# Gated graph layer, LSTM variant, batch-normed graph layer and top-2 expert layer

A Trainium2 kernel in raw Bass, and a series of changes to it. Each change is traced through the code, then its result is given.

One core keeps the activations in `rows` as 64 tiles of 128 rows and runs four residual sublayers over them: a gated graph layer, a 256-step recurrence, a graph layer with two batch norms, and a mixture of eight experts routed to two. Each sublayer starts with `bn_stats`, `row_stats` and `normalise`, the last split between the vector and scalar engines; in the first, second and fourth the tensor engine transposes the result into PSUM banks 4 to 7 and both engines copy it to `cols`. The engines run separate streams, partly Python-unrolled and partly in `Fori` loops, ordered against one another only by named semaphores that count up and are never reset. Many dependent vector instructions are held apart by `link`, which puts an increment of `dch` on an instruction and waits for the running count in `chain[0]`; its `times` argument is the number of trips when that instruction sits inside a `Fori`. The recurrence passes each time step from the tensor to the scalar to the vector engine and back through `z_ig`, `z_o`, `t_ig`, `t_o`, `c_new`, `t_c` and `h_done`.

## The inputs

The reference program's inputs, by name, type and shape:

~~~text
x: float32 [32, 256, 128]
adj: float32 [256, 256]
L0_gnn_bias_in: float32 [256, 128]
L0_gnn_bias_out: float32 [256, 128]
L0_gnn_gate_w_in: float32 [128, 1]
L0_gnn_gate_b_in: float32 [256, 1]
L0_gnn_gate_w_out: float32 [128, 1]
L0_gnn_gate_b_out: float32 [256, 1]
L0_gnn_loop_gate: float32 [128, 1]
L0_ffn_U_i: float32 [128, 128]
L0_ffn_V_i: float32 [128, 128]
L0_ffn_b_i: float32 [128]
L0_ffn_U_f: float32 [128, 128]
L0_ffn_V_f: float32 [128, 128]
L0_ffn_b_f: float32 [128]
L0_ffn_U_c: float32 [128, 128]
L0_ffn_V_c: float32 [128, 128]
L0_ffn_b_c: float32 [128]
L0_ffn_U_o: float32 [128, 128]
L0_ffn_V_o: float32 [128, 128]
L0_ffn_b_o: float32 [128]
L1_gnn_W1: float32 [256, 128]
L1_gnn_b1: float32 [256]
L1_gnn_g1: float32 [256]
L1_gnn_be1: float32 [256]
L1_gnn_W2: float32 [128, 256]
L1_gnn_b2: float32 [128]
L1_gnn_g2: float32 [128]
L1_gnn_be2: float32 [128]
L1_ffn_Wg: float32 [128, 8]
L1_ffn_bg: float32 [8]
L1_ffn_W1: float32 [8, 128, 512]
L1_ffn_b1: float32 [8, 512]
L1_ffn_W2: float32 [8, 512, 128]
L1_ffn_b2: float32 [8, 128]
~~~

## The kernel

This version passes the check below.

~~~python
from contextlib import ExitStack
import concourse.bass as bass
from concourse import mybir
F32 = mybir.dt.float32
I32 = mybir.dt.int32
ALU = mybir.AluOpType
ACT = mybir.ActivationFunctionType
AX = mybir.AxisListType
B, N, D = 32, 256, 128
P = 128
C = N // P
TILES = C * B
Q = 4
GROUPS = TILES // Q
BANK = Q * P
H1 = 256
HC = H1 // P
E, F = 8, 512
J = F // P
GATES = 3
STEPS = BANK // B
BLOCKS = N // STEPS
EPS = 1e-5
RSQRT_MAGIC = float(0x5F3759DF)
NEWTON = 3
def peeled(eng, n, body):
    body(0)
    if n > 1:
        with eng.Fori(1, n) as i:
            body(i)
def build(nc, x, adj, bias_in, bias_out, gate_w_in, gate_b_in, gate_w_out, gate_b_out, loop_gate,
          U_i, V_i, b_i, U_c, V_c, b_c, U_o, V_o, b_o, W1, b1, g1, be1, W2, b2, g2, be2,
          Wg, bg, mW1, mb1, mW2, mb2, out):
    x_v = x.rearrange("b (c p) d -> p c b d", p=P)
    out_v = out.rearrange("b (c p) d -> p c b d", p=P)
    ctx = ExitStack()
    with ctx:
        def sb(name, shape, dt=F32):
            return ctx.enter_context(nc.sbuf_tensor(name, shape, dt))
        def sem(name):
            return ctx.enter_context(nc.semaphore(name))
        rows = sb("rows", [P, TILES, D])
        nrm = sb("nrm", [P, TILES, D])
        cols = sb("cols", [P, TILES * P])
        hid = sb("hid", [P, HC * TILES * P])
        hs = hid[:, 0:(N + 1) * B].rearrange("p (t b) -> p t b", b=B)
        h1 = hid[:, :].rearrange("p (c r) -> p c r", c=HC)
        w1e = hid[:, 0:E * F].rearrange("p (e f) -> p e f", e=E)
        w2e = hid[:, E * F:2 * E * F].rearrange("p (e j d) -> p e j d", e=E, j=J)
        b2diag = hid[:, 2 * E * F:2 * E * F + 16 * P].rearrange("p (k d) -> p k d", k=16)
        routeT = hid[:, 2 * E * F + 16 * P:2 * E * F + 20 * P].rearrange("p (k t) -> p k t", k=4)
        hbuf_at = 2 * E * F + 20 * P
        hbuf = hid[:, hbuf_at:hbuf_at + 2 * J * BANK].rearrange("p (u j t) -> p u j t", u=2, j=J)
        ident = sb("ident", [P, P])
        ones = sb("ones", [1, BANK])
        a_rows = sb("a_rows", [P, C, N])
        s_rows = sb("s_rows", [P, C, N])
        a_T = sb("a_T", [P, C, N])
        ah_T = sb("ah_T", [P, C, N])
        bin_sb = sb("bin_sb", [P, C, D])
        bout_sb = sb("bout_sb", [P, C, D])
        gw = sb("gw", [P, 3])
        gb = sb("gb", [P, 2, C])
        gbh = sb("gbh", [P, 2, C])
        gates = sb("gates", [P, 4, TILES])
        U = sb("U", [P, GATES, P])
        V = sb("V", [P, GATES, P])
        bl = sb("bl", [1, GATES * P])
        w_in = sb("w_in", [P, 4, P])
        w_T = sb("w_T", [P, 4, P])
        bn1 = sb("bn1", [P, 3, HC])
        bn2 = sb("bn2", [P, 3])
        mb1_rows = sb("mb1_rows", [E * J, P])
        mb1_T = sb("mb1_T", [P, E * J])
        wg_sb = sb("wg_sb", [P, E])
        bg_sb = sb("bg_sb", [P, E])
        stats = sb("stats", [P, TILES, 6])
        bst = sb("bst", [P, HC + 1, GROUPS, 6])
        tmp = sb("tmp", [P, 4, TILES])
        rstd = sb("rstd", [P, TILES])
        nmr = sb("nmr", [P, TILES])
        small = sb("small", [P, 16])
        mv = sb("mv", [P, HC + 1, 2])
        bsc = sb("bsc", [P, HC + 1])
        bsh = sb("bsh", [P, HC + 1])
        work = sb("work", [P, 2, Q, D])
        T = sb("T", [P, 3, B])
        hc = sb("hc", [P, B])
        ig = sb("ig", [P, B])
        cell = sb("cell", [P, B])
        tc = sb("tc", [P, B])
        logit = sb("logit", [P, TILES, E])
        m1 = sb("m1", [P, TILES])
        m2 = sb("m2", [P, TILES])
        pos = sb("pos", [P, E])
        ps = ctx.enter_context(nc.psum_tensor("ps", [P, 8, BANK], F32))
        route = nrm[:, 0:4, :].rearrange("p a b -> p (a b)").rearrange("p (g e) -> p g e", e=E)
        mk = [nrm[:, 4 + 4 * k:8 + 4 * k, :].rearrange("p a b -> p (a b)").rearrange(
            "p (g e) -> p g e", e=E) for k in range(3)]
        ld_x = [sem(f"ld_x{n}") for n in range(8)]
        ld_adj = sem("ld_adj")
        ld_gnn = sem("ld_gnn")
        ld_lstm = sem("ld_lstm")
        ld_bn = sem("ld_bn")
        ld_small = sem("ld_small")
        ld_moe = sem("ld_moe")
        ld_diag = sem("ld_diag")
        zero_done = sem("zero_done")
        ident_done = sem("ident_done")
        consts = sem("consts")
        dch = sem("dch")
        prep_T = sem("prep_T")
        prep_used = sem("prep_used")
        s_scaled = sem("s_scaled")
        half_bias = sem("half_bias")
        stat_done = [sem(f"stat_done{n}") for n in range(4)]
        nrm_v = [sem(f"nrm_v{n}") for n in range(4)]
        nrm_s = [sem(f"nrm_s{n}") for n in range(4)]
        tp = [sem(f"tp{n}") for n in range(5)]
        tp_v = [sem(f"tp_v{n}") for n in range(5)]
        tp_s = [sem(f"tp_s{n}") for n in range(5)]
        gate_ps = sem("gate_ps")
        gate_th = sem("gate_th")
        gate_done = sem("gate_done")
        agg = sem("agg")
        agg_used = sem("agg_used")
        s1_act = sem("s1_act")
        s1_free = sem("s1_free")
        mixed = sem("mixed")
        mstep = sem("mstep")
        lstm_w = sem("lstm_w")
        first_in = sem("first_in")
        z_ig = sem("z_ig")
        z_o = sem("z_o")
        t_ig = sem("t_ig")
        t_o = sem("t_o")
        t_c = sem("t_c")
        c_done = sem("c_done")
        c_new = sem("c_new")
        h_done = sem("h_done")
        x2_done = sem("x2_done")
        ga_v = sem("ga_v")
        ga_s = sem("ga_s")
        ga = sem("ga")
        hp = sem("hp")
        hp_ev = sem("hp_ev")
        bn1_done = sem("bn1_done")
        relu_done = sem("relu_done")
        op = sem("op")
        op_ev = sem("op_ev")
        bn2_done = sem("bn2_done")
        y_v = sem("y_v")
        y_s = sem("y_s")
        x3_done = sem("x3_done")
        lg = sem("lg")
        lg_exp = sem("lg_exp")
        lg_dif = sem("lg_dif")
        route_done = sem("route_done")
        rT = sem("rT")
        rT_ev = sem("rT_ev")
        b2_ps = sem("b2_ps")
        b2_added = sem("b2_added")
        up = sem("up")
        gelu = sem("gelu")
        down = sem("down")
        accd = sem("accd")
        stored = sem("stored")
        block = ctx.enter_context(nc.Block())
        @block.sync
        def _(sp):
            for n in range(8):
                c, b0 = n // 4, 8 * (n % 4)
                sp.dma_start(rows[:, c * B + b0:c * B + b0 + 8, :],
                             x_v[:, c, b0:b0 + 8, :]).then_inc(ld_x[n], 16)
            sp.wait_ge(op, GROUPS)
            sp.wait_ge(zero_done, 1)
            for e in range(E):
                sp.dma_start(w1e[:, e, :], mW1[e]).then_inc(ld_moe, 16)
            for e in range(E):
                sp.dma_start(w2e[:, e, :, :],
                             mW2[e].rearrange("(j p) d -> p j d", p=P)).then_inc(ld_moe, 16)
            for k in range(16):
                sp.dma_start(b2diag[E * k:E * k + E, k, :], mb2).then_inc(ld_diag, 16)
            for q in range(GROUPS):
                sp.wait_ge(accd, E * (q + 1))
                c, b0 = q // 8, Q * (q % 8)
                sp.dma_start(out_v[:, c, b0:b0 + Q, :],
                             rows[:, Q * q:Q * q + Q, :]).then_inc(stored, 16)
            sp.wait_ge(stored, 16 * GROUPS)
        @block.gpsimd
        def _(pool):
            nc.gpsimd.memset(ident[:, :], 0.0).then_inc(consts, 1)
            nc.gpsimd.memset(ones[:, :], 1.0).then_inc(consts, 1)
            nc.gpsimd.memset(hs[:, 0, :], 0.0).then_inc(consts, 1)
            nc.gpsimd.memset(cell[:, :], 0.0).then_inc(consts, 1)
            nc.gpsimd.iota(pos[:, :], [[-1, E]], base=E, channel_multiplier=0,
                           allow_small_or_imprecise_dtypes=True).then_inc(consts, 1)
            pool.wait_ge(consts, 1)
            nc.gpsimd.affine_select(out=ident[:, :], in_=ident[:, :], compare_op=ALU.not_equal, fill=1.0,
                                    base=0, pattern=[[-1, P]], channel_multiplier=1).then_inc(ident_done, 1)
            pool.wait_ge(op, GROUPS)
            nc.gpsimd.memset(b2diag[:, :, :], 0.0).then_inc(zero_done, 1)
        def cols_view(c, i, by_time):
            if not by_time:
                return cols[:, bass.ds(BANK * i + 8 * c * BANK, BANK)]
            v = cols[:, :].rearrange("p (t b) -> p b t", b=B)
            return v[:, bass.ds(Q * i, Q), c * P:(c + 1) * P]
        @block.scalar
        def _(act):
            act.dma_start(a_rows[:, :, :], adj.rearrange("(c p) m -> p c m", p=P)).then_inc(ld_adj, 16)
            for k, w in enumerate((gate_w_in, gate_w_out, loop_gate)):
                act.dma_start(gw[:, k:k + 1], w).then_inc(ld_gnn, 16)
            for k, w in enumerate((gate_b_in, gate_b_out)):
                act.dma_start(gb[:, k, :], w.rearrange("(c p) a -> p (c a)", p=P),
                              allow_slow_non_contiguous=True).then_inc(ld_gnn, 16)
            act.dma_start(bin_sb[:, :, :], bias_in.rearrange("(c p) d -> p c d", p=P)).then_inc(ld_gnn, 16)
            act.dma_start(bout_sb[:, :, :], bias_out.rearrange("(c p) d -> p c d", p=P)).then_inc(ld_gnn, 16)
            for k, (u, v, b) in enumerate(((U_i, V_i, b_i), (U_c, V_c, b_c), (U_o, V_o, b_o))):
                act.dma_start(U[:, k, :], u).then_inc(ld_lstm, 16)
                act.dma_start(V[:, k, :], v).then_inc(ld_lstm, 16)
                act.dma_start(bl[0:1, k * P:(k + 1) * P],
                              b.rearrange("(a n) -> a n", a=1)).then_inc(ld_lstm, 16)
            act.dma_start(w_in[:, 0:2, :], W1.rearrange("(c p) d -> p c d", p=P)).then_inc(ld_bn, 16)
            act.dma_start(w_in[:, 2:4, :], W2.rearrange("o (c h) -> o c h", h=P)).then_inc(ld_bn, 16)
            act.dma_start(mb1_rows[:, :], mb1.rearrange("e (j p) -> (e j) p", p=P)).then_inc(ld_bn, 16)
            for k, v in enumerate((b1, g1, be1)):
                act.dma_start(bn1[:, k, :], v.rearrange("(c p) -> p c", p=P),
                              allow_slow_non_contiguous=True).then_inc(ld_small, 16)
            for k, v in enumerate((b2, g2, be2)):
                act.dma_start(bn2[:, k:k + 1], v.rearrange("(p a) -> p a", a=1)).then_inc(ld_small, 16)
            act.dma_start(wg_sb[:, :], Wg).then_inc(ld_small, 16)
            act.dma_start(bg_sb[:, :], bg.rearrange("(a n) -> a n", a=1).to_broadcast([P, E])).then_inc(ld_small, 16)
            def normalise(n):
                act.wait_ge(stat_done[n], 1)
                with act.Fori(0, GROUPS // 2) as i:
                    for u in range(Q):
                        g = 2 * Q * i + Q + u
                        last = nc.scalar.activation(
                            nrm[:, bass.ds(g, 1), :], rows[:, bass.ds(g, 1), :], ACT.Identity,
                            bias=nmr[:, bass.ds(g, 1)], scale=rstd[:, bass.ds(g, 1)])
                    last.then_inc(nrm_s[n], 1)
            def copy_out(n, by_time=False):
                for c in range(C):
                    with act.Fori(0, 2) as i:
                        for u in (1, 3):
                            act.wait_ge(tp[n], 8 * c + 4 * i + (u + 1))
                            nc.scalar.copy(cols_view(c, 4 * i + u, by_time), ps[:, 4 + u, :] if not by_time
                                           else ps[:, 4 + u, :].rearrange("p (b t) -> p b t", b=Q)
                                           ).then_inc(tp_s[n], 1)
            normalise(0)
            copy_out(0)
            act.wait_ge(gate_ps, 1)
            act.wait_ge(half_bias, 1)
            lgates = ps[:, 0, 0:3 * TILES].rearrange("p (g k) -> p k g", k=3)
            for k in range(3):
                for c in range(C):
                    last = nc.scalar.activation(
                        gates[:, k, c * B:(c + 1) * B], lgates[:, k, c * B:(c + 1) * B], ACT.Tanh,
                        scale=0.5, bias=gbh[:, k, c:c + 1] if k < 2 else 0.0)
            last.then_inc(gate_th, 1)
            act.wait_ge(gate_done, 1)
            for c in range(C):
                def scaled_bias(i):
                    for u in range(2):
                        if c or not isinstance(i, int):
                            act.wait_ge(s1_free, 8 * c + 2 * i + (u - 1))
                        for t in range(Q):
                            g = c * B + 2 * Q * i + (Q * u + t)
                            last = nc.scalar.activation(work[:, u, t, :], bout_sb[:, c, :], ACT.Identity,
                                                        scale=gates[:, 1, bass.ds(g, 1)])
                        last.then_inc(s1_act, 1)
                peeled(act, 4, scaled_bias)
            normalise(1)
            copy_out(1, by_time=True)
            def steps(i, base=0):
                for s in range(2 * STEPS):
                    bank = 3 * (s // STEPS)
                    col = (s % STEPS) * B
                    t = 2 * STEPS * i + s
                    act.wait_ge(z_ig, t + 1)
                    nc.scalar.activation(T[:, 0:2, :], ps[:, bank:bank + 2, col:col + B],
                                         ACT.Tanh).then_inc(t_ig, 1)
                    act.wait_ge(z_o, t + 1)
                    nc.scalar.activation(T[:, 2, :], ps[:, bank + 2, col:col + B],
                                         ACT.Tanh).then_inc(t_o, 1)
                    act.wait_ge(c_new, t + 1)
                    nc.scalar.activation(tc[:, :], cell[:, :], ACT.Tanh, scale=0.5).then_inc(t_c, 1)
            with act.Fori(0, BLOCKS // 2) as i:
                steps(i)
            normalise(2)
            with act.Fori(0, 4) as i:
                for u in (1, 3):
                    act.wait_ge(ga, 4 * i + (u + 1))
                    nc.scalar.copy(cols[:, bass.ds(BANK * 4 * i + BANK * u, BANK)],
                                   ps[:, 4 + u, :]).then_inc(ga_s, 1)
            act.wait_ge(ld_small, 128)
            def hidden(i):
                for k in range(HC):
                    act.wait_ge(hp, HC * i + (k + 1))
                    nc.scalar.activation(h1[:, k, bass.ds(BANK * i, BANK)], ps[:, k, :], ACT.Identity,
                                         bias=bn1[:, 0, k:k + 1]).then_inc(hp_ev, 1)
            with act.Fori(0, GROUPS) as i:
                hidden(i)
            act.wait_ge(bn1_done, 1)
            with act.Fori(0, GROUPS) as i:
                for k in range(HC):
                    v = h1[:, k, bass.ds(BANK * i, BANK)]
                    nc.scalar.activation(v, v, ACT.Relu, bias=bsh[:, k:k + 1],
                                         scale=bsc[:, k:k + 1]).then_inc(relu_done, 1)
            act.wait_ge(bn2_done, 1)
            with act.Fori(0, GROUPS // 2) as i:
                v = cols[:, bass.ds(2 * BANK * i + BANK, BANK)]
                nc.scalar.activation(v, v, ACT.Identity, bias=bsh[:, HC:HC + 1],
                                     scale=bsc[:, HC:HC + 1]).then_inc(y_s, 1)
            normalise(3)
            copy_out(3)
            act.wait_ge(lg_dif, 1)
            nc.scalar.activation(m2[:, :], m2[:, :], ACT.Exp).then_inc(lg_exp, 1)
            def experts(q):
                for e in range(E):
                    u = e % 2
                    if not (isinstance(q, int) and e < 2):
                        act.wait_ge(down, E * q + (e - 1))
                    for j in range(J):
                        act.wait_ge(up, E * J * q + (J * e + j + 1))
                        nc.scalar.activation(hbuf[:, u, j, :], ps[:, j, :], ACT.Gelu,
                                             bias=mb1_T[:, J * e + j:J * e + j + 1]).then_inc(gelu, 1)
            peeled(act, GROUPS, experts)
        @block.vector
        def _(dve):
            chain = [0]
            def link(ins, times=1):
                chain[0] += times
                ins.then_inc(dch, 1)
                dve.wait_ge(dch, chain[0])
            def rsqrt(y, v, t):
                link(nc.vector.tensor_scalar(t.bitcast(I32), v.bitcast(I32), 1, None,
                                             ALU.logical_shift_right))
                link(nc.vector.tensor_scalar(y.bitcast(I32), t.bitcast(I32), -1.0, RSQRT_MAGIC,
                                             ALU.mult, ALU.add))
                for _ in range(NEWTON):
                    link(nc.vector.scalar_tensor_tensor(out=t, in0=y, scalar=-0.5, in1=y,
                                                        op0=ALU.mult, op1=ALU.mult))
                    link(nc.vector.tensor_tensor(t, t, v, ALU.mult))
                    link(nc.vector.scalar_tensor_tensor(out=y, in0=t, scalar=1.5, in1=y,
                                                        op0=ALU.add, op1=ALU.mult))
            def row_stats(n):
                me, qe = stats[:, :, 1], stats[:, :, 2]
                mo, qo = stats[:, :, 4], stats[:, :, 5]
                link(nc.vector.tensor_tensor(tmp[:, 0, :], me, mo, ALU.subtract))
                link(nc.vector.tensor_tensor(tmp[:, 1, :], qe, qo, ALU.add))
                link(nc.vector.tensor_tensor(tmp[:, 0, :], tmp[:, 0, :], tmp[:, 0, :], ALU.mult))
                link(nc.vector.tensor_scalar(tmp[:, 1, :], tmp[:, 1, :], 1.0 / D, EPS, ALU.mult, ALU.add))
                link(nc.vector.scalar_tensor_tensor(out=tmp[:, 2, :], in0=tmp[:, 0, :], scalar=0.25,
                                                    in1=tmp[:, 1, :], op0=ALU.mult, op1=ALU.add))
                link(nc.vector.tensor_tensor(tmp[:, 3, :], me, mo, ALU.add))
                rsqrt(rstd[:, :], tmp[:, 2, :], tmp[:, 0, :])
                nc.vector.scalar_tensor_tensor(out=nmr[:, :], in0=tmp[:, 3, :], scalar=-0.5,
                                               in1=rstd[:, :], op0=ALU.mult,
                                               op1=ALU.mult).then_inc(stat_done[n], 1)
                dve.wait_ge(stat_done[n], 1)
            def normalise(n):
                with dve.Fori(0, GROUPS // 2) as i:
                    for u in range(Q):
                        g = 2 * Q * i + u
                        last = nc.vector.tensor_scalar(
                            nrm[:, bass.ds(g, 1), :], rows[:, bass.ds(g, 1), :],
                            rstd[:, bass.ds(g, 1)], nmr[:, bass.ds(g, 1)], ALU.mult, ALU.add)
                    last.then_inc(nrm_v[n], 1)
            def copy_out(n, by_time=False):
                for c in range(C):
                    with dve.Fori(0, 2) as i:
                        for u in (0, 2):
                            dve.wait_ge(tp[n], 8 * c + 4 * i + (u + 1))
                            nc.vector.tensor_copy(cols_view(c, 4 * i + u, by_time),
                                                  ps[:, 4 + u, :] if not by_time
                                                  else ps[:, 4 + u, :].rearrange("p (b t) -> p b t", b=Q)
                                                  ).then_inc(tp_v[n], 1)
            def all_tiles_stats():
                with dve.Fori(0, TILES // 8) as i:
                    for u in range(8):
                        last = nc.vector.bn_stats(stats[:, bass.ds(8 * i + u, 1), :].rearrange("p a b -> p (a b)"),
                                                  rows[:, bass.ds(8 * i + u, 1), :].rearrange("p a b -> p (a b)"))
                return last
            for n in range(8):
                dve.wait_ge(ld_x[n], 16)
                for g in range(8 * n, 8 * n + 8):
                    last = nc.vector.bn_stats(stats[:, g, :], rows[:, g, :])
            link(last)
            row_stats(0)
            normalise(0)
            dve.wait_ge(prep_T, 1)
            link(nc.vector.tensor_copy(a_T[:, :, :].rearrange("p c n -> p (c n)"), ps[:, 0, :]))
            dve.wait_ge(prep_T, 2)
            link(nc.vector.tensor_copy(w_T[:, :, :].rearrange("p c n -> p (c n)"), ps[:, 1, :]))
            dve.wait_ge(prep_T, 3)
            nc.vector.tensor_copy(mb1_T[:, :], ps[:, 2, 0:E * J]).then_inc(prep_used, 1)
            dve.wait_ge(ident_done, 1)
            dve.wait_ge(ld_adj, 16)
            link(nc.vector.tensor_copy(s_rows[:, :, :], a_rows[:, :, :]))
            for c in range(C):
                v = s_rows[:, c, c * P:(c + 1) * P]
                link(nc.vector.tensor_tensor(v, v, ident[:, :], ALU.add))
            link(nc.vector.tensor_reduce(small[:, 0:2], s_rows[:, :, :], AX.X, ALU.add))
            link(nc.vector.tensor_reduce(small[:, 2:4], a_T[:, :, :], AX.X, ALU.add))
            for c in range(C):
                link(nc.vector.tensor_tensor(work[:, 0, c, :], a_rows[:, c, c * P:(c + 1) * P],
                                             ident[:, :], ALU.mult))
            link(nc.vector.tensor_reduce(small[:, 4:6], work[:, 0, 0:2, :], AX.X, ALU.add))
            link(nc.vector.tensor_tensor(small[:, 0:2], small[:, 0:2], small[:, 2:4], ALU.add))
            link(nc.vector.tensor_tensor(small[:, 0:2], small[:, 0:2], small[:, 4:6], ALU.subtract))
            rsqrt(small[:, 6:8], small[:, 0:2], small[:, 8:10])
            for c in range(C):
                last = nc.vector.tensor_scalar(s_rows[:, c, :], s_rows[:, c, :], small[:, 6 + c:7 + c],
                                               None, ALU.mult)
            last.then_inc(s_scaled, 1)
            copy_out(0)
            dve.wait_ge(prep_T, 4)
            for c in range(C):
                last = nc.vector.tensor_scalar(ah_T[:, c, :], ps[:, 3, c * N:(c + 1) * N],
                                               small[:, 6 + c:7 + c], None, ALU.mult)
            last.then_inc(prep_used, 1)
            dve.wait_ge(ld_lstm, 16 * 9)
            for k, half in enumerate((0.5, 1.0, 0.5)):
                nc.vector.tensor_scalar(U[:, k, :], U[:, k, :], half, None, ALU.mult)
                nc.vector.tensor_scalar(V[:, k, :], V[:, k, :], 0.5 * half, None, ALU.mult)
                last = nc.vector.tensor_scalar(bl[0:1, k * P:(k + 1) * P], bl[0:1, k * P:(k + 1) * P],
                                               half, None, ALU.mult)
            last.then_inc(lstm_w, 1)
            dve.wait_ge(ld_gnn, 16 * 7)
            nc.vector.tensor_scalar(gbh[:, :, :], gb[:, :, :], 0.5, None, ALU.mult).then_inc(half_bias, 1)
            dve.wait_ge(gate_th, 1)
            link(nc.vector.tensor_scalar(gates[:, 0:3, :], gates[:, 0:3, :], 0.5, 0.5, ALU.mult, ALU.add))
            nc.vector.tensor_tensor(gates[:, 3, :], gates[:, 0, :], gates[:, 1, :],
                                    ALU.add).then_inc(gate_done, 1)
            dve.wait_ge(gate_done, 1)
            for c in range(C):
                def messages(i):
                    for u in range(2):
                        at = 8 * c + 2 * i + u
                        dve.wait_ge(s1_act, at + 1)
                        w = [work[:, u, t, :] for t in range(Q)]
                        gs = [c * B + 2 * Q * i + (Q * u + t) for t in range(Q)]
                        for t in range(Q):
                            last = nc.vector.scalar_tensor_tensor(
                                out=w[t], in0=bin_sb[:, c, :], scalar=gates[:, 0, bass.ds(gs[t], 1)],
                                in1=w[t], op0=ALU.mult, op1=ALU.add)
                        last.then_inc(mstep, 1)
                        dve.wait_ge(mstep, 3 * at + 1)
                        for t in range(Q):
                            last = nc.vector.scalar_tensor_tensor(
                                out=w[t], in0=nrm[:, bass.ds(gs[t], 1), :].rearrange("p a b -> p (a b)"), scalar=gates[:, 2, bass.ds(gs[t], 1)],
                                in1=w[t], op0=ALU.mult, op1=ALU.add)
                        last.then_inc(mstep, 1)
                        dve.wait_ge(mstep, 3 * at + 2)
                        dve.wait_ge(agg, at + 1)
                        for t in range(Q):
                            last = nc.vector.scalar_tensor_tensor(
                                out=w[t], in0=ps[:, u, t * D:(t + 1) * D],
                                scalar=gates[:, 3, bass.ds(gs[t], 1)], in1=w[t], op0=ALU.mult, op1=ALU.add)
                        last.then_inc(mstep, 1)
                        dve.wait_ge(mstep, 3 * at + 3)
                        nc.vector.scalar_tensor_tensor(
                            out=rows[:, bass.ds(gs[0], Q), :], in0=work[:, u, :, :], scalar=0.0,
                            in1=rows[:, bass.ds(gs[0], Q), :], op0=ALU.max, op1=ALU.add).then_inc(s1_free, 1)
                with dve.Fori(0, 4) as i:
                    messages(i)
            dve.wait_ge(s1_free, GROUPS)
            link(all_tiles_stats(), TILES // 8)
            row_stats(1)
            normalise(1)
            copy_out(1, by_time=True)
            dve.wait_ge(consts, 5)
            def steps(i):
                for s in range(2 * STEPS):
                    t = 2 * STEPS * i + s
                    nc.vector.scalar_tensor_tensor(out=hc[:, :], in0=hs[:, bass.ds(t, 1), :].rearrange("p a b -> p (a b)"),
                                                   scalar=0.5, in1=cell[:, :], op0=ALU.mult,
                                                   op1=ALU.mult).then_inc(c_done, 1)
                    dve.wait_ge(t_ig, t + 1)
                    nc.vector.scalar_tensor_tensor(out=ig[:, :], in0=T[:, 0, :], scalar=1.0, in1=T[:, 1, :],
                                                   op0=ALU.add, op1=ALU.mult).then_inc(c_done, 1)
                    dve.wait_ge(c_done, 2 * t + 2)
                    nc.vector.tensor_tensor(cell[:, :], hc[:, :], ig[:, :], ALU.add).then_inc(c_new, 1)
                    dve.wait_ge(t_o, t + 1)
                    dve.wait_ge(t_c, t + 1)
                    nc.vector.scalar_tensor_tensor(out=hs[:, bass.ds(t + 1, 1), :].rearrange("p a b -> p (a b)"), in0=T[:, 2, :],
                                                   scalar=1.0, in1=tc[:, :], op0=ALU.add,
                                                   op1=ALU.mult).then_inc(h_done, 1)
                    dve.wait_ge(h_done, t + 1)
            with dve.Fori(0, BLOCKS // 2) as i:
                steps(i)
            with dve.Fori(0, GROUPS // 4) as i:
                for u in range(4):
                    dve.wait_ge(tp[2], 4 * i + (u + 1))
                    v = rows[:, bass.ds(4 * Q * i + Q * u, Q), :].rearrange("p a b -> p (a b)")
                    nc.vector.scalar_tensor_tensor(out=v, in0=ps[:, 4 + u, :], scalar=0.5, in1=v,
                                                   op0=ALU.mult, op1=ALU.add).then_inc(x2_done, 1)
            dve.wait_ge(x2_done, GROUPS)
            link(all_tiles_stats(), TILES // 8)
            row_stats(2)
            normalise(2)
            with dve.Fori(0, 4) as i:
                for u in (0, 2):
                    dve.wait_ge(ga, 4 * i + (u + 1))
                    nc.vector.tensor_copy(cols[:, bass.ds(BANK * 4 * i + BANK * u, BANK)],
                                          ps[:, 4 + u, :]).then_inc(ga_v, 1)
            with dve.Fori(0, GROUPS) as i:
                for k in range(HC):
                    dve.wait_ge(hp_ev, HC * i + (k + 1))
                    last = nc.vector.bn_stats(bst[:, k, bass.ds(i, 1), :].rearrange("p a b -> p (a b)"),
                                              h1[:, k, bass.ds(BANK * i, BANK)])
            link(last, GROUPS)
            def bn_finish(ks, gamma, beta, done):
                n = len(ks)
                k0 = ks[0]
                for k in ks:
                    last = nc.vector.bn_aggr(mv[:, k, :], bst[:, k, :, :].rearrange("p g s -> p (g s)"))
                link(last)
                link(nc.vector.tensor_scalar(small[:, 0:n], mv[:, k0:k0 + n, 1], EPS, None, ALU.add))
                rsqrt(small[:, 2:2 + n], small[:, 0:n], small[:, 4:4 + n])
                link(nc.vector.tensor_tensor(bsc[:, k0:k0 + n], small[:, 2:2 + n], gamma, ALU.mult))
                link(nc.vector.tensor_tensor(small[:, 0:n], mv[:, k0:k0 + n, 0], bsc[:, k0:k0 + n], ALU.mult))
                nc.vector.tensor_tensor(bsh[:, k0:k0 + n], beta, small[:, 0:n],
                                        ALU.subtract).then_inc(done, 1)
                dve.wait_ge(done, 1)
            dve.wait_ge(ld_small, 128)
            bn_finish([0, 1], bn1[:, 1, :], bn1[:, 2, :], bn1_done)
            with dve.Fori(0, GROUPS // 2) as i:
                for u in range(2):
                    dve.wait_ge(op, 2 * i + (u + 1))
                    v = cols[:, bass.ds(2 * BANK * i + BANK * u, BANK)]
                    nc.vector.tensor_scalar(v, ps[:, 2 + u, :], bn2[:, 0:1], None, ALU.add).then_inc(op_ev, 1)
                    dve.wait_ge(op_ev, 2 * i + (u + 1))
                    last = nc.vector.bn_stats(bst[:, HC, bass.ds(2 * i + u, 1), :].rearrange("p a b -> p (a b)"), v)
            link(last, GROUPS // 2)
            bn_finish([2], bn2[:, 1:2], bn2[:, 2:3], bn2_done)
            with dve.Fori(0, GROUPS // 2) as i:
                v = cols[:, bass.ds(2 * BANK * i, BANK)]
                nc.vector.tensor_scalar(v, v, bsc[:, HC:HC + 1], bsh[:, HC:HC + 1],
                                        ALU.mult, ALU.add).then_inc(y_v, 1)
            with dve.Fori(0, GROUPS // 4) as i:
                for u in range(4):
                    dve.wait_ge(tp[4], 4 * i + (u + 1))
                    v = rows[:, :, :].rearrange("p (c b) d -> p b c d", c=C)[:, bass.ds(8 * i + 2 * u, 2), :, :]
                    s = ps[:, 4 + u, :].rearrange("p (b c d) -> p b c d", b=2, c=C)
                    nc.vector.tensor_tensor(v, v, s, ALU.add).then_inc(x3_done, 1)
            dve.wait_ge(x3_done, GROUPS)
            link(all_tiles_stats(), TILES // 8)
            row_stats(3)
            normalise(3)
            copy_out(3)
            dve.wait_ge(lg, 1)
            lps = ps[:, 0, :].rearrange("p (g e) -> p g e", e=E)
            def over(v):
                return v.unsqueeze(2).to_broadcast([P, TILES, E])
            def each(v):
                return v.unsqueeze(1).to_broadcast([P, TILES, E])
            def first_of(mask, m, scratch):
                link(nc.vector.tensor_tensor(scratch, logit[:, :, :], over(m), ALU.is_equal))
                link(nc.vector.tensor_tensor(scratch, scratch, each(pos[:, :]), ALU.mult))
                link(nc.vector.tensor_reduce(tmp[:, 0, :], scratch, AX.X, ALU.max))
                link(nc.vector.tensor_tensor(mask, scratch, over(tmp[:, 0, :]), ALU.is_equal))
            dve.wait_ge(tp[3], GROUPS)
            link(nc.vector.tensor_tensor(logit[:, :, :], lps, each(bg_sb[:, :]), ALU.add))
            link(nc.vector.tensor_reduce(m1[:, :], logit[:, :, :], AX.X, ALU.max))
            first_of(mk[0], m1[:, :], mk[2])
            link(nc.vector.scalar_tensor_tensor(out=logit[:, :, :], in0=mk[0], scalar=-1e30,
                                                in1=logit[:, :, :], op0=ALU.mult, op1=ALU.add))
            link(nc.vector.tensor_reduce(m2[:, :], logit[:, :, :], AX.X, ALU.max))
            first_of(mk[1], m2[:, :], mk[2])
            nc.vector.tensor_tensor(m2[:, :], m2[:, :], m1[:, :], ALU.subtract).then_inc(lg_dif, 1)
            dve.wait_ge(lg_exp, 1)
            link(nc.vector.tensor_scalar(tmp[:, 0, :], m2[:, :], 1.0, None, ALU.add))
            link(nc.vector.reciprocal(tmp[:, 1, :], tmp[:, 0, :]))
            link(nc.vector.tensor_tensor(tmp[:, 2, :], tmp[:, 1, :], m2[:, :], ALU.mult))
            link(nc.vector.tensor_tensor(mk[0], mk[0], over(tmp[:, 1, :]), ALU.mult))
            link(nc.vector.tensor_tensor(mk[1], mk[1], over(tmp[:, 2, :]), ALU.mult))
            nc.vector.tensor_tensor(route, mk[0], mk[1], ALU.add).then_inc(route_done, 1)
            dve.wait_ge(rT, 1)
            nc.vector.tensor_copy(routeT[:, :, :].rearrange("p k t -> p (k t)"), ps[:, 1, :]).then_inc(rT_ev, 1)
            for q in range(GROUPS):
                dve.wait_ge(b2_ps, q + 1)
                v = rows[:, Q * q:Q * q + Q, :].rearrange("p a b -> p (a b)")
                nc.vector.tensor_tensor(v, v, ps[:, 2 + q % 2, :], ALU.add).then_inc(b2_added, 1)
            dve.wait_ge(b2_added, GROUPS)
            def experts(q):
                for e in range(E):
                    dve.wait_ge(down, E * q + (e + 1))
                    if e:
                        dve.wait_ge(accd, E * q + e)
                    for t in range(Q):
                        v = rows[:, bass.ds(Q * q + t, 1), :].rearrange("p a b -> p (a b)")
                        last = nc.vector.scalar_tensor_tensor(
                            out=v, in0=ps[:, 4 + e % 2, t * D:(t + 1) * D],
                            scalar=route[:, bass.ds(Q * q + t, 1), e:e + 1].rearrange("p a b -> p (a b)"), in1=v, op0=ALU.mult, op1=ALU.add)
                    last.then_inc(accd, 1)
            with dve.Fori(0, GROUPS) as q:
                experts(q)
        @block.tensor
        def _(pe):
            def transposes(n, source, ready):
                for q in range(GROUPS):
                    ready(q)
                    if q >= 4:
                        if q % 2 == 0:
                            pe.wait_ge(tp_v[n], (q - 4) // 2 + 1)
                        else:
                            pe.wait_ge(tp_s[n], (q - 5) // 2 + 1)
                    for t in range(Q):
                        last = nc.tensor.transpose(ps[:, 4 + q % 4, t * P:(t + 1) * P], source(q, t),
                                                   ident[:, :])
                    last.then_inc(tp[n], 1)
            def normalised(n):
                def ready(q):
                    pe.wait_ge(nrm_v[n] if q % 2 == 0 else nrm_s[n], q // 2 + 1)
                return ready
            pe.wait_ge(ident_done, 1)
            pe.wait_ge(ld_adj, 16)
            for cm in range(C):
                for cn in range(C):
                    last = nc.tensor.transpose(ps[:, 0, (cm * C + cn) * P:(cm * C + cn + 1) * P],
                                               a_rows[:, cn, cm * P:(cm + 1) * P], ident[:, :])
            last.then_inc(prep_T, 1)
            pe.wait_ge(ld_bn, 48)
            for k in range(4):
                last = nc.tensor.transpose(ps[:, 1, k * P:(k + 1) * P], w_in[:, k, :], ident[:, :])
            last.then_inc(prep_T, 1)
            nc.tensor.transpose(ps[:, 2, 0:E * J], mb1_rows[:, :], ident[0:E * J, 0:E * J]).then_inc(prep_T, 1)
            transposes(0, lambda q, t: nrm[:, Q * q + t, :], normalised(0))
            pe.wait_ge(s_scaled, 1)
            for cm in range(C):
                for cn in range(C):
                    last = nc.tensor.transpose(ps[:, 3, (cm * C + cn) * P:(cm * C + cn + 1) * P],
                                               s_rows[:, cn, cm * P:(cm + 1) * P], ident[:, :])
            last.then_inc(prep_T, 1)
            pe.wait_ge(ld_gnn, 16 * 7)
            pe.wait_ge(prep_used, 2)
            for g in range(TILES):
                if g % Q == 0:
                    q = g // Q
                    pe.wait_ge(tp_v[0] if q % 2 == 0 else tp_s[0], q // 2 + 1)
                last = nc.tensor.matmul(ps[:, 0, 3 * g:3 * g + 3], cols[:, g * P:(g + 1) * P], gw[:, :],
                                        start=True, stop=True)
            last.then_inc(gate_ps, 1)
            pe.wait_ge(gate_th, 1)
            for c in range(C):
                def aggregate(i):
                    for u in range(2):
                        if c or not isinstance(i, int):
                            pe.wait_ge(mstep, 24 * c + 6 * i + (3 * u - 3))
                        for cm in range(C):
                            last = nc.tensor.matmul(
                                ps[:, u, :], a_T[:, cm, c * P:(c + 1) * P],
                                nrm[:, bass.ds(cm * B + 2 * Q * i + Q * u, Q), :].rearrange("p a b -> p (a b)"),
                                start=(cm == 0), stop=(cm == C - 1))
                        last.then_inc(agg, 1)
                peeled(pe, 4, aggregate)
            transposes(1, lambda q, t: nrm[:, Q * q + t, :], normalised(1))
            def gate_inputs(blk, bank0, k, quarter):
                o = ps[:, bank0 + k, quarter * P:(quarter + 1) * P]
                nc.tensor.matmul(o, bl[0:1, k * P:(k + 1) * P], ones[0:1, 0:P], start=(quarter == 0),
                                 stop=True, skip_group_check=True)
                return nc.tensor.matmul(o, U[:, k, :], cols[:, bass.ds(blk * BANK + quarter * P, P)],
                                        start=False, stop=True, skip_group_check=True)
            pe.wait_ge(lstm_w, 1)
            pe.wait_ge(consts, 5)
            pe.wait_ge(tp_v[1], GROUPS // 2)
            pe.wait_ge(tp_s[1], GROUPS // 2)
            pe.wait_ge(s1_free, GROUPS)
            for k in range(GATES):
                for quarter in range(Q):
                    gate_inputs(0, 0, k, quarter)
            def steps(i, last_round):
                for s in range(2 * STEPS):
                    bank0 = 3 * (s // STEPS)
                    col = (s % STEPS) * B
                    if not (isinstance(i, int) and i == 0 and s == 0):
                        pe.wait_ge(h_done, 2 * STEPS * i + s)
                    h = hs[:, bass.ds(2 * STEPS * i + s, 1), :].rearrange("p a b -> p (a b)")
                    for k in range(GATES):
                        mm = nc.tensor.matmul(ps[:, bank0 + k, col:col + B], V[:, k, :], h,
                                              start=False, stop=True, skip_group_check=True)
                        if k:
                            mm.then_inc(z_ig if k == 1 else z_o, 1)
                    piece = s % STEPS
                    if piece < GATES * Q and not (last_round and s >= STEPS):
                        gate_inputs(2 * i + (s // STEPS + 1), 3 - bank0, piece // Q, piece % Q)
            steps(0, False)
            with pe.Fori(1, BLOCKS // 2 - 1) as i:
                steps(i, False)
            steps(BLOCKS // 2 - 1, True)
            pe.wait_ge(h_done, N)
            def bank_read(q):
                if q >= 4:
                    pe.wait_ge(x2_done, q - 3)
            for q in range(GROUPS):
                bank_read(q)
                for t in range(Q):
                    g = Q * q + t
                    c, b = g // B, g % B
                    last = nc.tensor.transpose(ps[:, 4 + q % 4, t * P:(t + 1) * P],
                                               hs[:, 1 + c * P:1 + (c + 1) * P, b], ident[:, :])
                last.then_inc(tp[2], 1)
            pe.wait_ge(nrm_v[2], GROUPS // 2)
            pe.wait_ge(nrm_s[2], GROUPS // 2)
            for q in range(GROUPS):
                if q >= 4:
                    pe.wait_ge(ga_v if q % 2 == 0 else ga_s, (q - 4) // 2 + 1)
                for t in range(2):
                    b = 2 * q + t
                    for cm in range(C):
                        last = nc.tensor.matmul(ps[:, 4 + q % 4, t * N:(t + 1) * N],
                                                nrm[:, cm * B + b, :], ah_T[:, cm, :],
                                                start=(cm == 0), stop=(cm == C - 1))
                last.then_inc(ga, 1)
            pe.wait_ge(ga_v, GROUPS // 2)
            pe.wait_ge(ga_s, GROUPS // 2)
            def hidden(i):
                for k in range(HC):
                    if not isinstance(i, int):
                        pe.wait_ge(hp_ev, HC * i + (k - 1))
                    nc.tensor.matmul(ps[:, k, :], w_T[:, k, :], cols[:, bass.ds(BANK * i, BANK)],
                                     start=True, stop=True).then_inc(hp, 1)
            peeled(pe, GROUPS, hidden)
            def output_layer(i):
                for u in range(2):
                    if not isinstance(i, int):
                        pe.wait_ge(op_ev, 2 * i + (u - 1))
                    for k in range(HC):
                        pe.wait_ge(relu_done, 4 * i + (2 * u + k + 1))
                        last = nc.tensor.matmul(ps[:, 2 + u, :], w_T[:, 2 + k, :],
                                                h1[:, k, bass.ds(2 * BANK * i + BANK * u, BANK)],
                                                start=(k == 0), stop=(k == HC - 1))
                    last.then_inc(op, 1)
            peeled(pe, GROUPS // 2, output_layer)
            for q in range(GROUPS):
                pe.wait_ge(y_v if q % 2 == 0 else y_s, q // 2 + 1)
                if q >= 4:
                    pe.wait_ge(x3_done, q - 3)
                for t in range(Q):
                    last = nc.tensor.transpose(ps[:, 4 + q % 4, t * P:(t + 1) * P],
                                               cols[:, (Q * q + t) * P:(Q * q + t + 1) * P], ident[:, :])
                last.then_inc(tp[4], 1)
            transposes(3, lambda q, t: nrm[:, Q * q + t, :], normalised(3))
            pe.wait_ge(ld_small, 128)
            for g in range(TILES):
                if g % Q == 0:
                    q = g // Q
                    pe.wait_ge(tp_v[3] if q % 2 == 0 else tp_s[3], q // 2 + 1)
                last = nc.tensor.matmul(ps[:, 0, E * g:E * g + E], cols[:, g * P:(g + 1) * P], wg_sb[:, :],
                                        start=True, stop=True)
            last.then_inc(lg, 1)
            pe.wait_ge(route_done, 1)
            for k in range(4):
                last = nc.tensor.transpose(ps[:, 1, k * P:(k + 1) * P],
                                           route[:, 16 * k:16 * k + 16, :].rearrange("p g e -> p (g e)"),
                                           ident[:, :])
            last.then_inc(rT, 1)
            pe.wait_ge(rT_ev, 1)
            pe.wait_ge(ld_diag, 256)
            for q in range(GROUPS):
                if q >= 2:
                    pe.wait_ge(b2_added, q - 1)
                k, a = q // 4, 4 * (q % 4)
                nc.tensor.matmul(ps[:, 2 + q % 2, :], routeT[:, k, :],
                                 b2diag[:, a:a + 4, :].rearrange("p k d -> p (k d)"),
                                 start=True, stop=True).then_inc(b2_ps, 1)
            pe.wait_ge(ld_moe, 16 * 2 * E)
            pe.wait_ge(b2_added, GROUPS)
            def up_projection(q, e, first):
                for j in range(J):
                    if not (first and e == 0):
                        pe.wait_ge(gelu, E * J * q + (J * e + j - J + 1))
                    nc.tensor.matmul(ps[:, j, :], w1e[:, e, j * P:(j + 1) * P],
                                     cols[:, bass.ds(BANK * q, BANK)], start=True, stop=True).then_inc(up, 1)
            def down_projection(q, e, first):
                pe.wait_ge(gelu, E * J * q + (J * e + J))
                if not (first and e < 2):
                    pe.wait_ge(accd, E * q + (e - 1))
                for t in range(Q):
                    for j in range(J):
                        last = nc.tensor.matmul(ps[:, 4 + e % 2, t * D:(t + 1) * D],
                                                hbuf[:, e % 2, j, t * P:(t + 1) * P], w2e[:, e, j, :],
                                                start=(j == 0), stop=(j == J - 1))
                last.then_inc(down, 1)
            def experts(q):
                first = isinstance(q, int)
                up_projection(q, 0, first)
                for e in range(E):
                    if e + 1 < E:
                        up_projection(q, e + 1, first)
                    down_projection(q, e, first)
            peeled(pe, GROUPS, experts)
_ARGS = {"x": "x", "adj": "adj"}
_ARGS |= {k: "L0_gnn_" + k for k in ("bias_in", "bias_out", "gate_w_in", "gate_b_in", "gate_w_out",
                                    "gate_b_out", "loop_gate")}
_ARGS |= {k: "L0_ffn_" + k for k in ("U_i", "V_i", "b_i", "U_c", "V_c", "b_c", "U_o", "V_o", "b_o")}
_ARGS |= {k: "L1_gnn_" + k for k in ("W1", "b1", "g1", "be1", "W2", "b2", "g2", "be2")}
_ARGS |= {"Wg": "L1_ffn_Wg", "bg": "L1_ffn_bg", "mW1": "L1_ffn_W1", "mb1": "L1_ffn_b1",
          "mW2": "L1_ffn_W2", "mb2": "L1_ffn_b2"}
def kernel(**inputs):
    import numpy as np
    import concourse.bacc as bacc
    from concourse.bass_utils import run_bass_kernel_spmd
    nc = bacc.Bacc("TRN2", target_bir_lowering=False, num_devices=1)
    arrays, args = {}, {}
    for arg, name in _ARGS.items():
        a = np.ascontiguousarray(inputs[name])
        arrays[name] = a
        args[arg] = nc.dram_tensor(name, a.shape, mybir.dt.from_np(a.dtype), kind="ExternalInput").ap()
    out = nc.dram_tensor("out", (B, N, D), F32, kind="ExternalOutput").ap()
    build(nc, out=out, **args)
    r = run_bass_kernel_spmd(nc, [arrays], core_ids=[0])
    return r.results[0]["out"]
~~~

## The check

Each version is built for the chip and then run in the instruction-level simulator with its race detector on. The run must end, and the outputs must be finite and agree with the reference within bounds. A version can fail by a data race (a PSUM bank conflict among them), a semaphore race, a deadlock, NaN or inf, wrong values, a read of memory that it has not written, or a refusal by the build. The simulator fills memory that was never written with NaN and refuses most reads of bytes that still belong to an earlier tile.

## Change 1, to the kernel above

~~~diff
--- before.py
+++ after.py
@@ -533,7 +533,7 @@
                     nc.vector.tensor_scalar(v, ps[:, 2 + u, :], bn2[:, 0:1], None, ALU.add).then_inc(op_ev, 1)
                     dve.wait_ge(op_ev, 2 * i + (u + 1))
                     last = nc.vector.bn_stats(bst[:, HC, bass.ds(2 * i + u, 1), :].rearrange("p a b -> p (a b)"), v)
-            link(last, GROUPS // 2)
+            link(last)
             bn_finish([2], bn2[:, 1:2], bn2[:, 2:3], bn2_done)
             with dve.Fori(0, GROUPS // 2) as i:
                 v = cols[:, bass.ds(2 * BANK * i, BANK)]
~~~

The change drops the `GROUPS // 2` argument from the `link` call that follows the loop over the output layer's `bn_stats`. Two things are to be checked: whether the wait on `dch` holds until the last `bn_stats` into `bst[:, HC]` has finished before `bn_aggr` reads it, and whether later `link` waits in `bn_finish` and `row_stats` still reach the true count of `dch`.

Each of the 8 trips runs two `bn_stats` into `bst[:, HC]`, for groups `2 * i` and `2 * i + 1`, and `last` is the second. Its `then_inc(dch, 1)` runs every trip. With n increments before the loop, `dch` ends at n + 8, but the wait asks for n + 1, which trip 0 reaches at group 1. In the last trip the `op_ev` wait covers the `tensor_scalar` that fills `v`, not the `bn_stats` behind it.

The Trainium skill (VectorE: DVE Perf Modes) says that the drain after each vector instruction does not make a same-engine read after a write safe. `bn_aggr` reads all 16 groups, 96 values per partition, and no wait covers group 15's write: a data race on `bst`.

From here `chain[0]` is 7 below the true count. The link on `bn_aggr` asks for n + 2, met by trip 1, so the next read of `mv` is unheld, and the links of `row_stats(3)` lag equally. `bn_aggr` stands first in the vector stream, so its read breaks first.

Verdict: it fails with a data race.

Result: the version failed with a data race.

~~~text
RaceCondition: Single-core race (core 0)
READ(bst) without proper synchronization with prior op WRITE(bst) which is DVE instruction #1735, but this READ is only synchronized with DVE instructions through #1734.
Prior Instruction I-3747 : DVE BNStats out=[dt.float32@bst_set:R[DVE_tmp_3754][[288, 128], [1, 6]]] in=[dt.float32@cols_set:R[DVE_tmp_3743][[8192, 128], [1, 512]]]  update:S[dch]++1
Current Instruction I-3759 : DVE BNStatsAggregate wait:S[dch]>=124 out=[dt.float32@mv_set+4:[[6, 128], [1, 2]]] in=[dt.float32@bst_set+192:[[288, 128], [1, 96]]]  update:S[dch]++1
~~~

## Change 2, to the kernel above

~~~diff
--- before.py
+++ after.py
@@ -329,8 +329,8 @@
         @block.vector
         def _(dve):
             chain = [0]
-            def link(ins, times=1):
-                chain[0] += times
+            def link(ins):
+                chain[0] += 1
                 ins.then_inc(dch, 1)
                 dve.wait_ge(dch, chain[0])
             def rsqrt(y, v, t):
@@ -466,7 +466,7 @@
                 with dve.Fori(0, 4) as i:
                     messages(i)
             dve.wait_ge(s1_free, GROUPS)
-            link(all_tiles_stats(), TILES // 8)
+            link(all_tiles_stats())
             row_stats(1)
             normalise(1)
             copy_out(1, by_time=True)
@@ -497,7 +497,7 @@
                     nc.vector.scalar_tensor_tensor(out=v, in0=ps[:, 4 + u, :], scalar=0.5, in1=v,
                                                    op0=ALU.mult, op1=ALU.add).then_inc(x2_done, 1)
             dve.wait_ge(x2_done, GROUPS)
-            link(all_tiles_stats(), TILES // 8)
+            link(all_tiles_stats())
             row_stats(2)
             normalise(2)
             with dve.Fori(0, 4) as i:
@@ -510,7 +510,7 @@
                     dve.wait_ge(hp_ev, HC * i + (k + 1))
                     last = nc.vector.bn_stats(bst[:, k, bass.ds(i, 1), :].rearrange("p a b -> p (a b)"),
                                               h1[:, k, bass.ds(BANK * i, BANK)])
-            link(last, GROUPS)
+            link(last)
             def bn_finish(ks, gamma, beta, done):
                 n = len(ks)
                 k0 = ks[0]
@@ -533,7 +533,7 @@
                     nc.vector.tensor_scalar(v, ps[:, 2 + u, :], bn2[:, 0:1], None, ALU.add).then_inc(op_ev, 1)
                     dve.wait_ge(op_ev, 2 * i + (u + 1))
                     last = nc.vector.bn_stats(bst[:, HC, bass.ds(2 * i + u, 1), :].rearrange("p a b -> p (a b)"), v)
-            link(last, GROUPS // 2)
+            link(last)
             bn_finish([2], bn2[:, 1:2], bn2[:, 2:3], bn2_done)
             with dve.Fori(0, GROUPS // 2) as i:
                 v = cols[:, bass.ds(2 * BANK * i, BANK)]
@@ -546,7 +546,7 @@
                     s = ps[:, 4 + u, :].rearrange("p (b c d) -> p b c d", b=2, c=C)
                     nc.vector.tensor_tensor(v, v, s, ALU.add).then_inc(x3_done, 1)
             dve.wait_ge(x3_done, GROUPS)
-            link(all_tiles_stats(), TILES // 8)
+            link(all_tiles_stats())
             row_stats(3)
             normalise(3)
             copy_out(3)
~~~

The change removes the `times` parameter from `link`, so every call, including the five that follow a `Fori` loop, adds one to `chain[0]`. Two things are to be checked: whether `chain[0]` equals the number of increments `dch` receives when a linked instruction repeats in a loop, and whether `row_stats` and `bn_aggr` read `stats` and `bst` only after the last `bn_stats` has written them.

A linked instruction inside a `Fori` carries one `then_inc(dch, 1)` and performs it on every trip. The five loop calls give `dch` 8, 8, 16, 8 and 8 increments, 48 in all, while `chain[0]` grows by 5. The links before them, up to the one on `gates`, run once each, so both counts stand at 42 when the first loop call is reached. From there they part.

That call precedes `row_stats(1)`. `all_tiles_stats` runs 8 trips of 8 `bn_stats`, and only the eighth in each trip increments. The wait asks for one more than 42, which trip 0 supplies; no wait covers the 56 tiles of trips 1 to 7.

`row_stats(1)` opens with `link(nc.vector.tensor_tensor(tmp[:, 0, :], me, mo, ALU.subtract))`, which reads columns 1 and 4 of all 64 tiles. Being on the same engine does not order that read after the writes, so it is a data race on `stats`. The three `bn_aggr` reads of `bst` are exposed too but come later in the vector stream.

Verdict: it fails with a data race.

Result: the version failed with a data race.

~~~text
RaceCondition: Single-core race (core 0)
READ(stats) without proper synchronization with prior op WRITE(stats) which is DVE instruction #379, but this READ is only synchronized with DVE instructions through #378.
Prior Instruction I-2319 : DVE BNStats out=[dt.float32@stats_set:R[DVE_tmp_2332][[384, 128], [1, 6]]] in=[dt.float32@rows_set:R[DVE_tmp_2326][[8192, 128], [1, 128]]] 
Current Instruction I-2442 : DVE TensorTensor wait:S[dch]>=43 out=[dt.float32@tmp_set:[[256, 128], [1, 64]]] in=[dt.float32@stats_set+1:[[384, 128], [6, 64]], dt.float32@stats_set+4:[[384, 128], [6, 64]]] op=AluOpType.subtract  update:S[dch]++1
~~~

## Change 3, to the kernel above

~~~diff
--- before.py
+++ after.py
@@ -510,7 +510,7 @@
                     dve.wait_ge(hp_ev, HC * i + (k + 1))
                     last = nc.vector.bn_stats(bst[:, k, bass.ds(i, 1), :].rearrange("p a b -> p (a b)"),
                                               h1[:, k, bass.ds(BANK * i, BANK)])
-            link(last, GROUPS)
+            link(last)
             def bn_finish(ks, gamma, beta, done):
                 n = len(ks)
                 k0 = ks[0]
~~~

The change drops the `GROUPS` argument from the `link` call that follows the loop of `bn_stats` over `h1`. Two things are to be checked: whether every `dch` wait after that loop, in `bn_finish` and beyond, has a target that only its own instruction's completion can satisfy, and whether the last `bn_stats` into `bst` is complete before `bn_aggr` reads all the groups.

The loop runs 16 trips of two `bn_stats`, one per `k`, and `last` is the one for `k` = 1. Its `then_inc(dch, 1)` runs once per trip, so with n increments before the loop `dch` ends at n + 16 while `chain[0]` holds n + 1. The first `bn_finish` makes 15 links, 11 of them in `rsqrt`, with targets n + 2 to n + 16. The loop alone satisfies every one, so none waits for its own instruction, and later targets stay 15 short.

The wait directly behind the loop comes earlier still. It asks for n + 1, which the `k` = 1 `bn_stats` of trip 0 supplies. The `hp_ev` waits in the loop count the scalar engine's writes to `h1`, and `dve.wait_ge(ld_small, 128)` counts loads; neither counts a `bn_stats`.

`bn_aggr` for `k` = 0 then reads `bst[:, k, :, :]`, 16 groups of 6 values. No semaphore covers the `bn_stats` of groups 1 to 15, so this read of `bst` is a data race.

Verdict: it fails with a data race.

Result: the version failed with a data race.

~~~text
RaceCondition: Single-core race (core 0)
READ(bst) without proper synchronization with prior op WRITE(bst) which is DVE instruction #1657, but this READ is only synchronized with DVE instructions through #1656.
Prior Instruction I-3643 : DVE BNStats out=[dt.float32@bst_set:R[DVE_tmp_3654][[288, 128], [1, 6]]] in=[dt.float32@hid_set:R[DVE_tmp_3648][[16384, 128], [1, 512]]] 
Current Instruction I-3676 : DVE BNStatsAggregate wait:S[ld_small]>=128 out=[dt.float32@mv_set:[[6, 128], [1, 2]]] in=[dt.float32@bst_set:[[288, 128], [1, 96]]] 
~~~

## Change 4, to the kernel above

~~~diff
--- before.py
+++ after.py
@@ -488,7 +488,7 @@
                                                    scalar=1.0, in1=tc[:, :], op0=ALU.add,
                                                    op1=ALU.mult).then_inc(h_done, 1)
                     dve.wait_ge(h_done, t + 1)
-            with dve.Fori(0, BLOCKS // 2) as i:
+            for i in range(BLOCKS // 2):
                 steps(i)
             with dve.Fori(0, GROUPS // 4) as i:
                 for u in range(4):
@@ -687,7 +687,7 @@
                     if piece < GATES * Q and not (last_round and s >= STEPS):
                         gate_inputs(2 * i + (s // STEPS + 1), 3 - bank0, piece // Q, piece % Q)
             steps(0, False)
-            with pe.Fori(1, BLOCKS // 2 - 1) as i:
+            for i in range(1, BLOCKS // 2 - 1):
                 steps(i, False)
             steps(BLOCKS // 2 - 1, True)
             pe.wait_ge(h_done, N)
~~~

The change replaces the `Fori` loops around the vector and tensor engines' `steps` with Python loops, leaving the scalar engine's loop as it is. Two things are to be checked: whether the tensor engine's `steps` skips its `h_done` wait only at the first time step when `i` is an int, and whether the unrolled waits on `t_ig`, `t_o` and `t_c` match the counts the scalar `Fori` produces.

The skip reads `if not (isinstance(i, int) and i == 0 and s == 0)`. `range(1, BLOCKS // 2 - 1)` gives `i` from 1 to 6, so `i == 0` is false and all 32 steps of each round wait for `h_done` at `2 * STEPS * i + s`, 32 to 223. Round 0 skips only `s` = 0, where slot 0 of `hs` is the zeroed one behind `pe.wait_ge(consts, 5)`. Round 7 was already an int call. The targets therefore run 1 to 255, against one `h_done` per vector step, and `gate_inputs` still fills blocks 1 to 15.

The scalar `Fori` makes 8 trips of 32 steps, and each step increments `t_ig`, `t_o` and `t_c` once, 256 each. The vector loop visits the same `i`, 0 to 7, so `t` runs 0 to 255 and each wait for `t + 1` names its own step's increment. `c_done` gains two per step against `2 * t + 2`. `steps` contains no `link`, so unrolling it leaves `chain[0]` equal to the increments of `dch`.

Verdict: it passes the check.

Result: the version passed the check.

## Change 5, to the kernel above

~~~diff
--- before.py
+++ after.py
@@ -497,7 +497,7 @@
                     nc.vector.scalar_tensor_tensor(out=v, in0=ps[:, 4 + u, :], scalar=0.5, in1=v,
                                                    op0=ALU.mult, op1=ALU.add).then_inc(x2_done, 1)
             dve.wait_ge(x2_done, GROUPS)
-            link(all_tiles_stats(), TILES // 8)
+            link(all_tiles_stats())
             row_stats(2)
             normalise(2)
             with dve.Fori(0, 4) as i:
~~~

The change drops the `TILES // 8` argument from the `link` call around the `all_tiles_stats()` that precedes `row_stats(2)`. Two things are to be checked: whether all of `stats` is written before the first instructions of `row_stats(2)` read it, and whether the `dch` targets of the links after this point, in `rsqrt` and `bn_finish`, still count all earlier increments.

`all_tiles_stats()` runs 8 trips of 8 `bn_stats` and returns the eighth, which carries `then_inc(dch, 1)`. With n increments before the loop, `dch` ends at n + 8, while the wait now asks for n + 1 and trip 0 supplies it. `dve.wait_ge(x2_done, GROUPS)` stands ahead of the loop and orders the reads of `rows`, not the writes of `stats`.

`row_stats(2)` starts by subtracting `mo` from `me`, columns 4 and 1 of `stats` over 64 tiles. No wait covers the `bn_stats` of trips 1 to 7, which write 56 of those tiles. Sitting earlier on the same engine does not make them complete, so this read is a data race on `stats`.

From here `chain[0]` is 7 below the true count. The first seven links of `row_stats(2)`, ending with the shift in `rsqrt`, have targets n + 2 to n + 8, which the loop alone satisfies. Later links, those of `bn_finish` included, name a count reached seven increments earlier. All of these waits stand behind the read of `stats`, which breaks first.

Verdict: it fails with a data race.

Result: the version failed with a data race.

~~~text
RaceCondition: Single-core race (core 0)
READ(stats) without proper synchronization with prior op WRITE(stats) which is DVE instruction #1541, but this READ is only synchronized with DVE instructions through #1540.
Prior Instruction I-3370 : DVE BNStats out=[dt.float32@stats_set:R[DVE_tmp_3383][[384, 128], [1, 6]]] in=[dt.float32@rows_set:R[DVE_tmp_3377][[8192, 128], [1, 128]]] 
Current Instruction I-3493 : DVE TensorTensor wait:S[dch]>=68 out=[dt.float32@tmp_set:[[256, 128], [1, 64]]] in=[dt.float32@stats_set+1:[[384, 128], [6, 64]], dt.float32@stats_set+4:[[384, 128], [6, 64]]] op=AluOpType.subtract  update:S[dch]++1
~~~

## Change 6, to the kernel above

~~~diff
--- before.py
+++ after.py
@@ -546,7 +546,7 @@
                     s = ps[:, 4 + u, :].rearrange("p (b c d) -> p b c d", b=2, c=C)
                     nc.vector.tensor_tensor(v, v, s, ALU.add).then_inc(x3_done, 1)
             dve.wait_ge(x3_done, GROUPS)
-            link(all_tiles_stats(), TILES // 8)
+            link(all_tiles_stats())
             row_stats(3)
             normalise(3)
             copy_out(3)
~~~

The change drops the `TILES // 8` argument from the `link` call around the `all_tiles_stats()` that precedes `row_stats(3)`. Two things are to be checked: whether the later `dch` waits, in `row_stats(3)`, `first_of` and the routing arithmetic, still wait for the instruction they are attached to, and whether the last `bn_stats` has written `stats` before `row_stats(3)` reads it.

The loop in `all_tiles_stats()` gives `dch` 8 increments, one per trip from the eighth `bn_stats`, while `chain[0]` now gains 1. Every later target is 7 low. The first seven links of `row_stats(3)` are satisfied by the loop alone. In `first_of`, the wait behind `tensor_reduce` into `tmp[:, 0, :]` names a count reached seven links earlier, so the `is_equal` after it is not held; the routing arithmetic lags in the same way. These waits all lie behind the first read in `row_stats(3)`.

That read is `link(nc.vector.tensor_tensor(tmp[:, 0, :], me, mo, ALU.subtract))`, over columns 1 and 4 of `stats` for 64 tiles. The wait before it asks for one increment beyond the count at loop entry, which trip 0 supplies after 8 tiles. `dve.wait_ge(x3_done, GROUPS)` covers the additions into `rows`, not the statistics.

No semaphore covers the 56 `bn_stats` of trips 1 to 7, and place in the vector stream is not completion. The subtraction is a data race on `stats`, met before any lagging link.

Verdict: it fails with a data race.

Result: the version failed with a data race.

~~~text
RaceCondition: Single-core race (core 0)
READ(stats) without proper synchronization with prior op WRITE(stats) which is DVE instruction #1784, but this READ is only synchronized with DVE instructions through #1783.
Prior Instruction I-3868 : DVE BNStats out=[dt.float32@stats_set:R[DVE_tmp_3881][[384, 128], [1, 6]]] in=[dt.float32@rows_set:R[DVE_tmp_3875][[8192, 128], [1, 128]]] 
Current Instruction I-3991 : DVE TensorTensor wait:S[dch]>=147 out=[dt.float32@tmp_set:[[256, 128], [1, 64]]] in=[dt.float32@stats_set+1:[[384, 128], [6, 64]], dt.float32@stats_set+4:[[384, 128], [6, 64]]] op=AluOpType.subtract  update:S[dch]++1
~~~
